# A change to a kernel

A Trainium2 kernel in raw Bass. Each change is traced through the code before it is run; then its result is given, and at the end why.

## The inputs

From the reference program:

~~~python
kernel_name = 'mk_adj_preln_d1_adj_r2_a31870'
_drawn_inputs = setup_inputs
def setup_inputs(seed: int=0):
    np.random.seed(seed)
    _w = jnp.asarray
    def _rec_inputs():
        import jax
        import jax.numpy as jnp
        _gk = jax.random.key(seed)
        x = -0.001547 + 1.001 * jax.random.normal(jax.random.fold_in(_gk, 1), (1354, 64), jnp.float32)
        _w = (1.0 + jnp.arange(1354, dtype=jnp.float32)) ** (-0.5)
        _w = _w / _w.mean()
        _pij = jnp.clip(0.0118168 * _w[:, None] * _w[None, :], 0.0, 1.0)
        _a = jax.random.uniform(jax.random.fold_in(_gk, 2), (1354, 1354)) < _pij
        _a = jnp.logical_or(_a, jnp.eye(1354, dtype=bool))
        _af = _a.astype(jnp.float32)
        _af = _af * jax.random.uniform(jax.random.fold_in(_gk, 3), (1354, 1354), jnp.float32, 0.05, 1)
        adj = _af
        return (x, adj)
    x, adj = _rec_inputs()
    def _L0_gnn_setup():
        import jax, jax.numpy as jnp
        import numpy as np
        def _laplacian(A):
            d = jnp.sum(A, axis=-1)
            dinv = 1.0 / jnp.sqrt(d)
            return A * dinv[:, None] * dinv[None, :]
        def _poly(A, theta):
            t = jax.nn.sigmoid(theta)
            N = A.shape[-1]
            P = jnp.eye(N, dtype=A.dtype)
            seg = P
            for i in range(theta.shape[0]):
                seg = seg @ A
                P = P + seg * t[i]
            return P
        key = jax.random.key(seed)
        k1, k2, k3, k4 = jax.random.split(key, 4)
        N, DIN, DOUT, K_CHEB = (2048, 64, 64, 2)
        return {'x': jax.random.normal(k1, (N, DIN), dtype=jnp.float32), 'A': jax.random.uniform(k2, (N, N), dtype=jnp.float32), 'theta': jax.random.normal(k3, (K_CHEB,), dtype=jnp.float32), 'W': jax.random.normal(k4, (DOUT, DIN), dtype=jnp.float32) / np.float32(np.sqrt(DIN)), 'b': jnp.zeros((DOUT,), dtype=jnp.float32), 'k': 4}
    _L0_gnn_all = _L0_gnn_setup()
    _L0_gnn_in = {k: v for k, v in _L0_gnn_all.items() if k in ('theta', 'W', 'b')}
    del _L0_gnn_all
    return {'x': x, 'adj': adj, 'L0_gnn_theta': _L0_gnn_in['theta'], 'L0_gnn_W': _L0_gnn_in['W'], 'L0_gnn_b': _L0_gnn_in['b']}
def setup_inputs(seed=0):
    import zlib
    import numpy as np
    out = dict(_drawn_inputs(seed))
    spreads = {'L0_gnn_b': (0.0, 0.1)}
    factors = {'L0_gnn_theta': 64.0}
    for name, (base, spread) in spreads.items():
        noise = np.random.default_rng([zlib.crc32(name.encode()), seed]).standard_normal(out[name].shape)
        drawn = base * np.exp(spread * noise) if base else spread * noise
        out[name] = jnp.asarray(drawn.astype(out[name].dtype))
    for name, factor in factors.items():
        out[name] = (out[name] * factor).astype(out[name].dtype)
    return out
~~~

## The kernel

This version passes the check below. Parts that the changes do not touch are left out, as marked.

~~~python
from contextlib import ExitStack
import concourse.bass as bass
from concourse import mybir
def poly_graph_kernel(nc, x, adj, theta, W, b, out):
    f32, f32r, bf16, u32 = mybir.dt.float32, mybir.dt.float32r, mybir.dt.bfloat16, mybir.dt.uint32
    ALU, ACT, AX = mybir.AluOpType, mybir.ActivationFunctionType, mybir.AxisListType
    P = 128
    N, F = x.shape
    FULL = N // P
    NT = FULL + 1
    LAST = N - FULL * P
    NP = NT * P
    KEEP = 4
    EPS = 1e-5
    CH = [(c, min(c + 512, N)) for c in range(0, N, 512)]
    BLK = [range(c, min(c + 4, NT)) for c in range(0, NT, 4)]
    NC = len(BLK)
    RING = 3
    XR = 3
    HEAD = 2
    def rows(k):
        return P if k < FULL else LAST
    ctx = ExitStack()
    with ctx:
        def sb(name, shape, dt=f32):
            return ctx.enter_context(nc.sbuf_tensor(name, shape, dt))
        def sem(name):
            return ctx.enter_context(nc.semaphore(name))
        A_hi = sb("A_hi", [P, NT, N], f32r)
        A_lo = sb("A_lo", [P, NT, N], f32r)
        L_hi = sb("L_hi", [P, 2, NP], f32r)
        L_lo = sb("L_lo", [P, 2, NP], f32r)
        LT = sb("LT", [P, NP])
        row_stage = sb("row_stage", [P, 2, N])
        stream = sb("stream", [P, RING, N])
        prod = sb("prod", [P, XR, N])
# ... lines 37 to 42 stand in the diff
        W_sb = sb("W_sb", [F, F])
        WT_sb = sb("WT_sb", [F, F])
        b_bc = sb("b_bc", [P, F])
        th = sb("th", [P, 2])
        t = sb("t", [P, 2])
        vec32 = sb("vec32", [P, 32])
        vec32T = sb("vec32T", [P, 32])
        deg = sb("deg", [P, NT])
        rdeg = sb("rdeg", [P, NT])
        s = sb("s", [P, NT])
        D = sb("D", [P, NT])
        yv = sb("yv", [P, NT])
        zv = sb("zv", [P, NT])
        deg2 = sb("deg2", [P, NT])
        w = sb("w", [P, NT])
        diag = sb("diag", [P, NT])
        c_col = sb("c_col", [P, NT])
        tmp = sb("tmp", [P, NT])
        mean = sb("mean", [P, NT])
        rstd = sb("rstd", [P, NT])
        top = sb("top", [P, 8])
        top2 = sb("top2", [P, 16])
# ... lines 65 to 92 stand in the diff
        deg_ready, rdeg_ready, s_ready = sem("deg_ready"), sem("rdeg_ready"), sem("s_ready")
# ... lines 94 to 100 stand in the diff
        rs_in, rs_sqrt, rs_step = sem("rs_in"), sem("rs_sqrt"), sem("rs_step")
        vec_col, vec_turned, vec_stored, vec_in = sem("vec_col"), sem("vec_turned"), sem("vec_stored"), sem("vec_in")
        mv_done = sem("mv_done")
        V_scaled, V_ready, top_ready, index_ready, weight_ready = (
            sem("V_scaled"), sem("V_ready"), sem("top_ready"), sem("index_ready"), sem("weight_ready"))
# ... lines 106 to 112 stand in the diff
        block = ctx.enter_context(nc.Block())
        @block.sync
        def _(sp):
            def load_stage(m):
                sp.dma_start(row_stage[0:rows(m), m % 2, :],
                             adj[m * P:m * P + rows(m), :]).then_inc(stage_in[m % 2], 16)
            def load_stream(n):
                k = streamed[n]
                if n >= RING:
                    old = n - RING
                    if old < MV1:
                        sp.wait_ge(lo_ready, streamed[old] + 1)
                    else:
                        sp.wait_ge(mv_done, old - MV1 + 1)
                sp.dma_start(stream[0:rows(k), n % RING, :],
                             adj[k * P:k * P + rows(k), :]).then_inc(stream_in[n % RING], 16)
            def broadcast_vector(v):
                sp.wait_ge(vec_turned, v + 1)
                for q in range(4):
                    sp.dma_start(vec_cells[q], vec32T[32 * q:32 * q + NT, :]).then_inc(vec_stored, 16)
                sp.wait_ge(vec_stored, 64 * (v + 1))
# ... lines 134 to 163 stand in the diff
            load_stage(FULL)
            sp.wait_ge(term_added, KEEP * FULL)
            sp.dma_start(out[0:FULL * P, :].rearrange("(k p) f -> p k f", p=P),
                         y_out[:, 0:FULL, :]).then_inc(out_stored, 16)
            sp.wait_ge(term_added, KEEP * NT)
            sp.dma_start(out[FULL * P:N, :], y_out[0:LAST, FULL, :]).then_inc(out_stored, 16)
            sp.wait_ge(out_stored, 32)
        @block.gpsimd
        def _(pool):
            nc.gpsimd.memset(y_out[:, FULL, :], 0.0).then_inc(x_padded, 1)
            nc.gpsimd.memset(ident[:, :], 0.0).then_inc(ident_zero, 1)
# ... lines 175 to 184 stand in the diff
                pool.sem_inc(gather_begun, 1)
                for j in range(KEEP):
                    nc.gpsimd.indirect_dma_start(
                        gathered[:, j, :], None, g_dram[:, :],
                        bass.IndirectOffsetOnAxis(ap=index[:, j:j + 1], axis=0)).then_inc(gather_in, 16)
            pool.wait_ge(index_ready, NT)
            for j in range(KEEP):
                nc.gpsimd.indirect_dma_start(
                    gathered[0:LAST, j, :], None, g_dram[:, :],
# ... lines 194 to 211 stand in the diff
                    src = row_stage[:, k, :]
                else:
                    n = k - HEAD
                    act.wait_ge(stream_in[n % RING], 16 * (n // RING + 1))
                    src = stream[0:rows(k), n % RING, :]
                if k:
# ... lines 218 to 281 stand in the diff
        def _(dve):
            v = nc.vector
            def rsqrt_newton(dst, src, step_sem, base):
                v.reciprocal(dst, dst).then_inc(step_sem, 1)
                dve.wait_ge(step_sem, base + 1)
                v.tensor_tensor(tmp[:, :], dst, dst, ALU.mult).then_inc(step_sem, 1)
                dve.wait_ge(step_sem, base + 2)
                v.tensor_tensor(tmp[:, :], tmp[:, :], src, ALU.mult).then_inc(step_sem, 1)
                dve.wait_ge(step_sem, base + 3)
                v.tensor_scalar(tmp[:, :], tmp[:, :], -0.5, 1.5, ALU.mult, ALU.add).then_inc(step_sem, 1)
                dve.wait_ge(step_sem, base + 4)
                v.tensor_tensor(dst, dst, tmp[:, :], ALU.mult).then_inc(step_sem, 1)
                dve.wait_ge(step_sem, base + 5)
# ... lines 295 to 300 stand in the diff
            dve.wait_ge(t_part, 1)
            v.reciprocal(t[:, :], t[:, :]).then_inc(t_ready, 1)
# ... lines 303 to 384 stand in the diff
                        dve.wait_ge(mv_done, NT * n + k)
                    v.tensor_tensor_reduce(out=V[0:rows(k), 0:N], in0=stream[0:rows(k), i % RING, :],
# ... lines 387 to 409 stand in the diff
            dve.wait_ge(rs_step, 14)
            v.tensor_tensor(diag[:, :], c_col[:, :], deg[:, :], ALU.mult).then_inc(rs_step, 1)
            turn_vector(2, c_col[:, :])
            dve.wait_ge(rs_step, 15)
            dve.wait_ge(vec_in, 48)
            def add_terms(r):
                dve.wait_ge(gather_in, 16 * KEEP * (r + 1))
                nr = P if not isinstance(r, int) else rows(r)
                yr = y_out[0:nr, :, :].rearrange("p k f -> p (k f)")[:, bass.ds(r * F, F)]
                for j in range(KEEP):
                    if j:
                        dve.wait_ge(term_added, KEEP * r + j)
                    v.scalar_tensor_tensor(yr, gathered[0:nr, j, :], weight[0:nr, j:j + 1], yr,
                                           ALU.mult, ALU.add).then_inc(term_added, 1)
            def rank(r, slot, previous=True):
                dve.wait_ge(U_copied, r + 1)
                v.tensor_tensor(V[:, 0:N], prod_flat[:, bass.ds(slot * N, N)], vec_bc[:, :],
                                ALU.mult).then_inc(V_scaled, 1)
                dve.wait_ge(V_scaled, r + 1)
                v.scalar_tensor_tensor(V[:, bass.ds(r * P, P)], ident[:, :], diag[:, bass.ds(r, 1)],
                                       V[:, bass.ds(r * P, P)], ALU.mult, ALU.add).then_inc(V_ready, 1)
                dve.wait_ge(V_ready, r + 1)
                if previous:
                    add_terms(r - 1)
                v.max(top[:, :], V[:, 0:N]).then_inc(top_ready, 1)
                dve.wait_ge(top_ready, r + 1)
                if previous:
                    dve.wait_ge(term_added, KEEP * r)
                v.tensor_scalar(weight[:, :], top[:, 0:KEEP], c_col[:, bass.ds(r, 1)], None,
                                ALU.mult).then_inc(weight_ready, 1)
                v.max_index(index[:, :], top[:, :], V[:, 0:N]).then_inc(index_ready, 1)
                dve.wait_ge(weight_ready, r + 1)
# ... lines 442 to 452 stand in the diff
                dve.wait_ge(tail_chunk, n + 1)
                v.tensor_tensor(V[0:LAST, c0:c1], U[r % 2][0:LAST, c0:c1], vec_bc[0:LAST, c0:c1],
                                ALU.mult).then_inc(V_scaled, 1)
                if n == 0:
                    add_terms(r - 1)
                if n == 1:
                    dve.wait_ge(V_scaled, r + 2)
                    v.max(top2[0:LAST, 0:8], V[0:LAST, 0:c1]).then_inc(top_ready, 1)
            dve.wait_ge(V_scaled, r + 3)
            v.scalar_tensor_tensor(V[0:LAST, r * P:N], ident[0:LAST, 0:LAST], diag[0:LAST, r:r + 1],
                                   V[0:LAST, r * P:N], ALU.mult, ALU.add).then_inc(V_ready, 1)
            dve.wait_ge(V_ready, r + 1)
            v.max(top2[0:LAST, 8:16], V[0:LAST, CH[-1][0]:N]).then_inc(top_ready, 1)
            dve.wait_ge(top_ready, r + 2)
            v.max(top[0:LAST, :], top2[0:LAST, :]).then_inc(top_ready, 1)
            dve.wait_ge(top_ready, r + 3)
            v.max_index(index[0:LAST, :], top[0:LAST, :], V[0:LAST, 0:N]).then_inc(index_ready, 1)
            v.tensor_scalar(weight[0:LAST, :], top[0:LAST, 0:KEEP], c_col[0:LAST, r:r + 1], None,
                            ALU.mult).then_inc(weight_ready, 1)
# ... lines 472 to 474 left out
        def _(pe):
            mm = nc.tensor
            def transpose_bank(m_slot, c, bank):
                for k in BLK[c]:
                    ins = mm.transpose(T[0:rows(k), bank, (k % 4) * P:(k % 4 + 1) * P],
                                       row_stage[:, m_slot, k * P:k * P + rows(k)], ident[:, :])
                return ins
            def three_passes(p, k, c0, c1, cols):
                kr = rows(k)
                o = U[p][0:cols, c0:c1]
                hi = L_hi[0:kr, p, k * P:k * P + cols]
                lo = L_lo[0:kr, p, k * P:k * P + cols]
                mm.matmul(o, lo, A_hi[0:kr, k, c0:c1], start=(k == 0), stop=False)
                mm.matmul(o, hi, A_lo[0:kr, k, c0:c1], start=False, stop=False)
# ... lines 489 to 543 stand in the diff
                    ins = three_passes(m % 2, k, c0, c1, LAST)
                ins.then_inc(tail_chunk, 1)
_INS = ["x", "adj", "L0_gnn_theta", "L0_gnn_W", "L0_gnn_b"]
def kernel(**inputs):
    import numpy as _np
    import concourse.bacc as _bacc
    from concourse import mybir as _mybir
    from concourse.bass_utils import run_bass_kernel_spmd as _run
    nc = _bacc.Bacc("TRN2", target_bir_lowering=False, num_devices=1)
    arrays, args = {}, []
# ... lines 554 to 561 left out
~~~

## The check

Each version is built for the chip and then run in the instruction-level simulator with its race detector on. The run must end, and the outputs must be finite and agree with the reference within bounds. A version can fail by a data race, a semaphore race, a deadlock, NaN or inf, wrong values, a read of memory that it has not written, or a refusal by the build. The simulator fills memory that was never written with NaN and refuses most reads of bytes that still belong to an earlier tile.

## Change 1, to the kernel above

~~~diff
--- before.py
+++ after.py
@@ -37,6 +37,7 @@
         V = sb("V", [P, NP])
         vec_bc = sb("vec_bc", [P, N])
         y_out = sb("y_out", [P, NT, F])
+        h = sb("h", [P, NT, F])
         ident = sb("ident", [P, P])
         t0_ident = sb("t0_ident", [P, P])
         gathered = sb("gathered", [P, KEEP, F])
@@ -65,28 +66,28 @@
         weight = sb("weight", [P, KEEP])
         index = sb("index", [P, 8], u32)
         xc = V[:, 0:NT * F].rearrange("p (k f) -> p k f", f=F)
-        h = V[:, NT * F:2 * NT * F].rearrange("p (k f) -> p k f", f=F)
         prod_flat = prod[:, :, :].rearrange("p a n -> p (a n)")
-        hT = prod_flat[0:F, 0:NP]
-        g_sb = prod_flat[:, NP:NP + NT * F].rearrange("p (k f) -> p k f", f=F)
+        hT = prod[0:F, 2, :]
         act_junk = prod[:, 2, :]
         head_LT = LT[:, 0:8 * P].rearrange("p (a m q) -> p a m q", m=2, q=P)
         U = [ctx.enter_context(nc.psum_tensor(f"U{i}", [P, 3 * 512], f32)) for i in range(2)]
         T = ctx.enter_context(nc.psum_tensor("T", [P, 2, 512], f32))
-        hT_ps = U[0][0:F, 0:NP]
-        WT_ps = U[1][0:F, 1024:1024 + F]
+        hT_ps = U[1][0:F, 0:N]
+        WT_ps = U[1][0:F, 3 * 512 - F:3 * 512]
         g_ps = U[1][:, 0:NT * F].rearrange("p (k f) -> p k f", f=F)
         g_dram = nc.dram_tensor("g_scratch", [N, F], f32).ap()
         vec_dram = nc.dram_tensor("vec_scratch", [NP], f32).ap()
         vec_cells = vec_dram.rearrange("(k b q) -> b k q", b=4, q=32)
         stage_in = [sem(f"stage_in{i}") for i in range(2)]
         stream_in = [sem(f"stream_in{i}") for i in range(RING)]
-        x_in, small_in = sem("x_in"), sem("small_in")
+        x_in, theta_in, small_in = sem("x_in"), sem("theta_in"), sem("small_in")
         x_padded = sem("x_padded")
         ident_zero, ident_ready = sem("ident_zero"), sem("ident_ready")
         cleared = sem("cleared")
         th_exp, t_part, t_ready, t0i_ready = sem("th_exp"), sem("t_part"), sem("t_ready"), sem("t0i_ready")
-        ln_step, ln_sqrt_in, ln_sqrt, h_ready = sem("ln_step"), sem("ln_sqrt_in"), sem("ln_sqrt"), sem("h_ready")
+        ln_sum, ln_mean, ln_step, ln_centered = sem("ln_sum"), sem("ln_mean"), sem("ln_step"), sem("ln_centered")
+        ln_var, ln_sqrt_in, ln_sqrt, ln_newton, ln_rstd, h_ready = (
+            sem("ln_var"), sem("ln_sqrt_in"), sem("ln_sqrt"), sem("ln_newton"), sem("ln_rstd"), sem("h_ready"))
         hT_made, hT_copied, g_made, g_copied, g_stored = (
             sem("hT_made"), sem("hT_copied"), sem("g_made"), sem("g_copied"), sem("g_stored"))
         xb_ready = sem("xb_ready")
@@ -94,7 +95,6 @@
         hi_ready, lo_ready = sem("hi_ready"), sem("lo_ready")
         T_made, T_used = sem("T_made"), sem("T_used")
         hd_scaled, hd_diag, hd_Lhi, hd_Llo = sem("hd_scaled"), sem("hd_diag"), sem("hd_Lhi"), sem("hd_Llo")
-        LT_cleared = sem("LT_cleared")
         LT_scaled, LT_ready, Lhi_ready, Llo_ready = (
             sem("LT_scaled"), sem("LT_ready"), sem("Lhi_ready"), sem("Llo_ready"))
         U_done, U_copied, tail_chunk = sem("U_done"), sem("U_copied"), sem("tail_chunk")
@@ -106,7 +106,7 @@
         gather_begun, gather_in, term_added = sem("gather_begun"), sem("gather_in"), sem("term_added")
         out_stored = sem("out_stored")
         def T_count(m, c):
-            return 3 * m + c - 2
+            return 3 * m + c - 1
         streamed = list(range(HEAD, NT)) + list(range(NT)) * 2
         MV1 = NT - HEAD
         MV2 = MV1 + NT
@@ -134,30 +134,28 @@
                 sp.dma_start(vec_bc[:, :], vec_dram[0:N].partition_broadcast(P)).then_inc(vec_in, 16)
             load_stage(0)
             load_stage(1)
-            for n in range(MV1):
+            for n in range(MV1 + 1):
                 load_stream(n)
-            for n in range(MV1, MV1 + RING):
-                load_stream(n)
-            broadcast_vector(0)
             sp.wait_ge(lo_ready, HEAD)
-            sp.wait_ge(T_made, NC)
+            sp.wait_ge(T_made, NC + 1)
             load_stage(2)
             load_stage(3)
-            for n in range(MV1 + RING, MV2 + RING):
+            broadcast_vector(0)
+            for n in range(MV1 + 1, MV2 + RING):
                 load_stream(n)
-                if n == MV2:
+                if n == MV1 + 5:
                     sp.wait_ge(T_made, T_count(2, NC - 1))
                     load_stage(4)
+                if n == MV1 + 8:
+                    sp.wait_ge(T_made, T_count(3, NC - 1))
+                    load_stage(5)
             broadcast_vector(1)
             for n in range(MV2 + RING, len(streamed)):
                 load_stream(n)
-                if n == MV2 + RING + 2:
-                    sp.wait_ge(T_made, T_count(3, NC - 1))
-                    load_stage(5)
             broadcast_vector(2)
             with sp.Fori(3, FULL // 2) as pair:
                 for i in range(2):
-                    sp.wait_ge(T_made, 6 * pair + 3 * (i - 2))
+                    sp.wait_ge(T_made, 6 * pair + (3 * i - 5))
                     sp.dma_start(row_stage[:, i, :],
                                  adj[bass.ds((2 * pair + i) * P, P), :]).then_inc(stage_in[i], 16)
             sp.wait_ge(T_made, T_count(FULL - 2, NC - 1))
@@ -175,10 +173,24 @@
             pool.wait_ge(ident_zero, 1)
             nc.gpsimd.affine_select(out=ident[:, :], in_=ident[:, :], compare_op=ALU.not_equal, fill=1.0,
                                     base=0, pattern=[[-1, P]], channel_multiplier=1).then_inc(ident_ready, 1)
+            pool.wait_ge(x_in, 32)
+            mean_bc = mean[:, :].unsqueeze(2).to_broadcast([P, NT, F])
+            rstd_bc = rstd[:, :].unsqueeze(2).to_broadcast([P, NT, F])
+            pool.wait_ge(ln_mean, 1)
+            nc.gpsimd.tensor_tensor(xc, y_out[:, :, :], mean_bc, ALU.subtract).then_inc(ln_step, 1)
+            pool.wait_ge(ln_step, 1)
+            nc.gpsimd.tensor_tensor(h[:, :, :], xc, xc, ALU.mult).then_inc(ln_centered, 1)
+            nc.gpsimd.tensor_scalar(xc, xc, 0.0, None, ALU.max).then_inc(ln_step, 1)
+            pool.wait_ge(small_in, 32)
+            nc.gpsimd.tensor_tensor(y_out[:, :, :], y_out[:, :, :],
+                                    b_bc[:, :].unsqueeze(1).to_broadcast([P, NT, F]), ALU.add).then_inc(xb_ready, 1)
+            pool.wait_ge(ln_step, 2)
+            pool.wait_ge(ln_rstd, 1)
+            nc.gpsimd.tensor_tensor(h[:, :, :], xc, rstd_bc, ALU.mult).then_inc(h_ready, 1)
             pool.wait_ge(g_copied, 1)
             pool.dma_start(g_dram[0:FULL * P, :].rearrange("(k p) f -> p k f", p=P),
-                           g_sb[:, 0:FULL, :]).then_inc(g_stored, 16)
-            pool.dma_start(g_dram[FULL * P:N, :], g_sb[0:LAST, FULL, :]).then_inc(g_stored, 16)
+                           h[:, 0:FULL, :]).then_inc(g_stored, 16)
+            pool.dma_start(g_dram[FULL * P:N, :], h[0:LAST, FULL, :]).then_inc(g_stored, 16)
             pool.wait_ge(g_stored, 32)
             with pool.Fori(0, FULL) as r:
                 pool.wait_ge(index_ready, r + 1)
@@ -194,18 +206,9 @@
                     bass.IndirectOffsetOnAxis(ap=index[0:LAST, j:j + 1], axis=0)).then_inc(gather_in, 16)
         @block.scalar
         def _(act):
-            act.wait_ge(x_padded, 1)
-            act.dma_start(y_out[:, 0:FULL, :], x[0:FULL * P, :].rearrange("(k p) f -> p k f", p=P)).then_inc(x_in, 16)
-            act.dma_start(y_out[0:LAST, FULL, :], x[FULL * P:N, :]).then_inc(x_in, 16)
-            act.dma_start(th[:, :], theta.partition_broadcast(P)).then_inc(small_in, 16)
-            act.dma_start(b_bc[:, :], b.partition_broadcast(P)).then_inc(small_in, 16)
-            act.dma_start(W_sb[:, :], W).then_inc(small_in, 16)
-            act.wait_ge(small_in, 48)
+            act.dma_start(th[:, :], theta.partition_broadcast(P)).then_inc(theta_in, 16)
+            act.wait_ge(theta_in, 16)
             nc.scalar.activation(t[:, :], th[:, :], ACT.Exp, scale=-1.0).then_inc(th_exp, 1)
-            act.wait_ge(ln_sqrt_in, 1)
-            nc.scalar.activation(rstd[:, :], mean[:, :], ACT.Sqrt).then_inc(ln_sqrt, 1)
-            act.wait_ge(hT_made, 1)
-            nc.scalar.activation(hT, hT_ps, ACT.Copy).then_inc(hT_copied, 1)
             def row_sum(k):
                 if k < HEAD:
                     act.wait_ge(stage_in[k], 16)
@@ -218,64 +221,103 @@
                     act.wait_ge(deg_ready, k)
                 nc.scalar.activation(act_junk[0:rows(k), :], src, ACT.Copy,
                                      accum_out=deg[0:rows(k), k:k + 1]).then_inc(deg_ready, 1)
+            def head_scale(k, m0, m1, count):
+                kr = rows(k)
+                nc.scalar.activation(head_LT[0:kr, k % 4, m0:m1, :], T[0:kr, m0:m1, (k % 4) * P:(k % 4 + 1) * P],
+                                     ACT.Copy, scale=s[0:kr, k:k + 1]).then_inc(hd_scaled, 1)
+                act.wait_ge(hd_scaled, count)
+            def head_high(k, m0, m1):
+                kr = rows(k)
+                nc.scalar.activation(L_hi[0:kr, m0:m1, k * P:(k + 1) * P], head_LT[0:kr, k % 4, m0:m1, :],
+                                     ACT.Copy).then_inc(hd_Lhi, 1)
             act.wait_ge(cleared, 1)
             row_sum(0)
+            act.wait_ge(T_made, 1)
+            act.wait_ge(s_ready, 1)
+            head_scale(0, 0, 1, 1)
+            act.wait_ge(hd_diag, 1)
+            head_high(0, 0, 1)
+            act.wait_ge(T_made, 2)
+            head_scale(0, 1, 2, 2)
+            head_high(0, 1, 2)
             row_sum(1)
-            for k in range(NT):
-                kr = rows(k)
+            act.wait_ge(x_padded, 1)
+            act.dma_start(y_out[:, 0:FULL, :], x[0:FULL * P, :].rearrange("(k p) f -> p k f", p=P)).then_inc(x_in, 16)
+            act.dma_start(y_out[0:LAST, FULL, :], x[FULL * P:N, :]).then_inc(x_in, 16)
+            act.dma_start(b_bc[:, :], b.partition_broadcast(P)).then_inc(small_in, 16)
+            act.dma_start(W_sb[:, :], W).then_inc(small_in, 16)
+            for k in range(1, NT):
                 if k % 4 == 0:
-                    act.wait_ge(T_made, k // 4 + 1)
+                    act.wait_ge(T_made, k // 4 + 2)
+                if k + 1 < NT:
+                    row_sum(k + 1)
                 act.wait_ge(s_ready, k + 1)
                 if k >= 4:
-                    act.wait_ge(hd_Llo, k - 3)
-                scaled = nc.scalar.activation(head_LT[0:kr, k % 4, :, :],
-                                              T[0:kr, :, (k % 4) * P:(k % 4 + 1) * P], ACT.Copy,
-                                              scale=s[0:kr, k:k + 1])
-                scaled.then_inc(hd_scaled, 1)
-                if k + 2 < NT:
-                    row_sum(k + 2)
-                act.wait_ge(hd_scaled, k + 1)
+                    act.wait_ge(hd_Llo, k - 2)
+                head_scale(k, 0, 2, k + 2)
                 if k < HEAD:
                     act.wait_ge(hd_diag, k + 1)
                 if k % 4 == 3 or k == NT - 1:
                     act.sem_inc(T_used, 1)
-                nc.scalar.activation(L_hi[0:kr, :, k * P:(k + 1) * P], head_LT[0:kr, k % 4, :, :],
-                                     ACT.Copy).then_inc(hd_Lhi, 1)
-            act.wait_ge(rs_in, 1)
-            nc.scalar.activation(D[:, :], deg[:, :], ACT.Sqrt).then_inc(rs_sqrt, 1)
-            def transpose_scaled(m, p, bank0):
+                head_high(k, 0, 2)
+                if k == 6:
+                    act.wait_ge(ln_sqrt_in, 1)
+                    nc.scalar.activation(rstd[:, :], mean[:, :], ACT.Sqrt).then_inc(ln_sqrt, 1)
+                if k == NT - 2:
+                    act.wait_ge(rs_in, 1)
+                    nc.scalar.activation(D[:, :], deg[:, :], ACT.Sqrt).then_inc(rs_sqrt, 1)
+            def scale_bank(c, bank):
+                for k in BLK[c]:
+                    ins = nc.scalar.activation(LT[0:rows(k), k * P:(k + 1) * P],
+                                               T[0:rows(k), bank, (k % 4) * P:(k % 4 + 1) * P],
+                                               ACT.Copy, scale=s[0:rows(k), k:k + 1])
+                return ins
+            def scale_tile(m, bank0):
+                act.wait_ge(Llo_ready, m - 3 + NC)
                 for c in range(NC):
-                    act.wait_ge(T_made, 3 * m + (c - 2))
-                    for k in BLK[c]:
-                        ins = nc.scalar.activation(LT[0:rows(k), k * P:(k + 1) * P],
-                                                   T[0:rows(k), (bank0 + c) % 2, (k % 4) * P:(k % 4 + 1) * P],
-                                                   ACT.Copy, scale=s[0:rows(k), k:k + 1])
-                    ins.then_inc(T_used, 1)
+                    act.wait_ge(T_made, 3 * m + (c - 1))
+                    scale_bank(c, (bank0 + c) % 2).then_inc(T_used, 1)
+            def high_tile(m, p):
                 act.wait_ge(LT_ready, m - 1)
+                act.wait_ge(U_done, m - 1)
                 nc.scalar.activation(L_hi[:, p, :], LT[:, :], ACT.Copy).then_inc(Lhi_ready, 1)
             def copy_product(m, p, slot):
                 act.wait_ge(U_done, m + 1)
-                nc.scalar.activation(prod[:, slot, :] if isinstance(slot, int) else
-                                     prod_flat[:, bass.ds(slot * N, N)],
+                nc.scalar.activation(prod_flat[:, bass.ds(slot * N, N)],
                                      U[p][:, 0:N], ACT.Copy).then_inc(U_copied, 1)
-            act.wait_ge(LT_cleared, 1)
-            act.wait_ge(U_done, 1)
-            transpose_scaled(2, 0, 0)
-            act.wait_ge(g_stored, 32)
-            copy_product(0, 0, 0)
-            for m in (2, 3):
-                copy_product(m - 1, (m - 1) % 2, m - 1)
-                act.wait_ge(Llo_ready, m - 1)
-                transpose_scaled(m + 1, (m + 1) % 2, (m + 1) % 2)
+            for c in range(NC):
+                act.wait_ge(hd_Llo, (10, 12, 12)[c])
+                act.wait_ge(T_made, T_count(2, c))
+                scale_bank(c, c % 2).then_inc(T_used, 1)
+                act.wait_ge(T_used, NC + c + 1)
+                if c == 0:
+                    act.wait_ge(LT_ready, 1)
+                if c == NC - 1:
+                    act.wait_ge(U_done, 1)
+                cols = slice(BLK[c][0] * P, (BLK[c][-1] + 1) * P)
+                nc.scalar.activation(L_hi[:, 0, cols], LT[:, cols], ACT.Copy).then_inc(Lhi_ready, 1)
+                if c == 0:
+                    copy_product(0, 0, 0)
+            copy_product(1, 1, 1)
+            scale_tile(3, 1)
+            act.wait_ge(hT_made, 1)
+            nc.scalar.activation(hT, hT_ps, ACT.Copy).then_inc(hT_copied, 1)
+            nc.scalar.activation(WT_sb[:, :], WT_ps, ACT.Copy).then_inc(hT_copied, 1)
+            high_tile(3, 1)
+            act.wait_ge(g_made, 1)
+            nc.scalar.activation(h[:, :, :], g_ps, ACT.Copy).then_inc(g_copied, 1)
+            scale_tile(4, 0)
+            high_tile(4, 0)
+            copy_product(2, 0, 2)
             act.wait_ge(rs_in, 2)
             nc.scalar.activation(w[:, :], deg2[:, :], ACT.Sqrt).then_inc(rs_sqrt, 1)
             with act.Fori(2, FULL // 2) as pair:
                 for i in range(2):
                     m = 2 * pair
+                    scale_tile(m + (i + 1), (i + 1) % 2)
+                    high_tile(m + (i + 1), (i + 1) % 2)
                     act.wait_ge(V_scaled, m + (i - 3))
                     copy_product(m + (i - 1), (i + 1) % 2, (m + (i - 1)) % XR)
-                    act.wait_ge(Llo_ready, m + (i - 1))
-                    transpose_scaled(m + (i + 1), (i + 1) % 2, (i + 1) % 2)
             act.wait_ge(V_scaled, FULL - 3)
             copy_product(FULL - 1, 1, (FULL - 1) % XR)
         @block.vector
@@ -295,6 +337,7 @@
             v.memset(vec32[:, :], 0.0)
             v.memset(yv[:, :], 0.0)
             v.memset(zv[:, :], 0.0)
+            v.memset(LT[:, FULL * P:NP], 0.0)
             v.memset(deg[:, :], 1.0).then_inc(cleared, 1)
             dve.wait_ge(th_exp, 1)
             v.tensor_scalar_add(t[:, :], t[:, :], 1.0).then_inc(t_part, 1)
@@ -303,82 +346,94 @@
             dve.wait_ge(t_ready, 1)
             dve.wait_ge(ident_ready, 1)
             v.tensor_scalar(t0_ident[:, :], ident[:, :], t[:, 0:1], None, ALU.mult).then_inc(t0i_ready, 1)
-            dve.wait_ge(x_in, 32)
-            v.reduce_sum(mean[:, :], y_out[:, :, :], AX.X).then_inc(ln_step, 1)
-            dve.wait_ge(ln_step, 1)
-            v.tensor_scalar(mean[:, :], mean[:, :], 1.0 / F, None, ALU.mult).then_inc(ln_step, 1)
-            dve.wait_ge(ln_step, 2)
-            v.tensor_tensor(xc, y_out[:, :, :], mean[:, :].unsqueeze(2).to_broadcast([P, NT, F]),
-                            ALU.subtract).then_inc(ln_step, 1)
-            dve.wait_ge(ln_step, 3)
-            v.tensor_tensor(h, xc, xc, ALU.mult).then_inc(ln_step, 1)
-            dve.wait_ge(ln_step, 4)
-            v.reduce_sum(mean[:, :], h, AX.X).then_inc(ln_step, 1)
-            dve.wait_ge(ln_step, 5)
-            v.tensor_scalar(mean[:, :], mean[:, :], 1.0 / F, EPS, ALU.mult, ALU.add).then_inc(ln_sqrt_in, 1)
-            dve.wait_ge(ln_sqrt_in, 1)
-            dve.wait_ge(ln_sqrt, 1)
-            rsqrt_newton(rstd[:, :], mean[:, :], ln_step, 5)
-            v.scalar_tensor_tensor(h, xc, 0.0, rstd[:, :].unsqueeze(2).to_broadcast([P, NT, F]),
-                                   ALU.max, ALU.mult).then_inc(h_ready, 1)
-            dve.wait_ge(small_in, 48)
-            v.tensor_tensor(y_out[:, :, :], y_out[:, :, :], b_bc[:, :].unsqueeze(1).to_broadcast([P, NT, F]),
-                            ALU.add).then_inc(xb_ready, 1)
-            dve.wait_ge(hT_made, 1)
-            v.tensor_copy(WT_sb[:, :], WT_ps).then_inc(hT_copied, 1)
-            for k in range(NT):
-                kr = rows(k)
+            def source(k):
+                return row_stage[:, k, :] if k < HEAD else stream[0:rows(k), (k - HEAD) % RING, :]
+            def high(k):
                 if k < HEAD:
                     dve.wait_ge(stage_in[k], 16)
-                    src = row_stage[:, k, :]
                 else:
-                    n = k - HEAD
-                    dve.wait_ge(stream_in[n % RING], 16 * (n // RING + 1))
-                    src = stream[0:kr, n % RING, :]
-                v.tensor_copy(A_hi[0:kr, k, :], src).then_inc(hi_ready, 1)
+                    dve.wait_ge(stream_in[(k - HEAD) % RING], 16 * ((k - HEAD) // RING + 1))
+                v.tensor_copy(A_hi[0:rows(k), k, :], source(k)).then_inc(hi_ready, 1)
+            def low(k):
+                dve.wait_ge(hi_ready, k + 1)
+                v.tensor_tensor(A_lo[0:rows(k), k, :], source(k), A_hi[0:rows(k), k, :].bitcast(f32),
+                                ALU.subtract).then_inc(lo_ready, 1)
+            def scale_of(k):
                 dve.wait_ge(deg_ready, k + 1)
                 v.reciprocal(rdeg[:, k:k + 1], deg[:, k:k + 1]).then_inc(rdeg_ready, 1)
                 dve.wait_ge(rdeg_ready, k + 1)
                 v.tensor_scalar(s[:, k:k + 1], rdeg[:, k:k + 1], t[:, 1:2], None, ALU.mult).then_inc(s_ready, 1)
-                dve.wait_ge(hi_ready, k + 1)
-                v.tensor_tensor(A_lo[0:kr, k, :], src, A_hi[0:kr, k, :].bitcast(f32),
-                                ALU.subtract).then_inc(lo_ready, 1)
-                if k == 1:
-                    dve.wait_ge(g_made, 1)
-                    v.tensor_copy(g_sb[:, :, :], g_ps).then_inc(g_copied, 1)
-                if k < HEAD:
-                    dve.wait_ge(hd_scaled, k + 1)
-                    dve.wait_ge(t0i_ready, 1)
-                    v.tensor_tensor(head_LT[:, k, k, :], head_LT[:, k, k, :], t0_ident[:, :],
-                                    ALU.add).then_inc(hd_diag, 1)
-                dve.wait_ge(hd_Lhi, k + 1)
-                v.tensor_tensor(L_lo[0:kr, :, k * P:(k + 1) * P], head_LT[0:kr, k % 4, :, :],
-                                L_hi[0:kr, :, k * P:(k + 1) * P].bitcast(f32), ALU.subtract).then_inc(hd_Llo, 1)
-            dve.wait_ge(hd_Llo, NT)
-            v.memset(LT[:, FULL * P:NP], 0.0).then_inc(LT_cleared, 1)
-            v.tensor_scalar(deg[:, :], deg[:, :], 1.0, None, ALU.mult).then_inc(rs_in, 1)
-            dve.wait_ge(rs_sqrt, 1)
-            rsqrt_newton(D[:, :], deg[:, :], rs_step, 0)
+            def head_diagonal(k, count):
+                dve.wait_ge(hd_scaled, count)
+                v.tensor_tensor(head_LT[:, k, k, :], head_LT[:, k, k, :], t0_ident[:, :], ALU.add).then_inc(hd_diag, 1)
+            def head_low(k, m0, m1, count):
+                dve.wait_ge(hd_Lhi, count)
+                kr = rows(k)
+                v.tensor_tensor(L_lo[0:kr, m0:m1, k * P:(k + 1) * P], head_LT[0:kr, k % 4, m0:m1, :],
+                                L_hi[0:kr, m0:m1, k * P:(k + 1) * P].bitcast(f32), ALU.subtract).then_inc(hd_Llo, 1)
             def turn_vector(n, col):
                 v.tensor_copy(vec32[:, 0:NT], col).then_inc(vec_col, 1)
                 dve.wait_ge(vec_col, n + 1)
                 if n >= 1:
                     dve.wait_ge(vec_stored, 64 * n)
                 v.transpose(vec32T[:, :], vec32[:, :]).then_inc(vec_turned, 1)
-            def split_L(m, p):
+            dve.wait_ge(t0i_ready, 1)
+            high(0)
+            scale_of(0)
+            low(0)
+            head_diagonal(0, 1)
+            head_low(0, 0, 1, 1)
+            high(1)
+            head_low(0, 1, 2, 2)
+            scale_of(1)
+            low(1)
+            head_diagonal(1, 3)
+            for k in range(1, NT):
+                if k + 1 < NT:
+                    high(k + 1)
+                    scale_of(k + 1)
+                head_low(k, 0, 2, k + 2)
+                if k + 1 < NT:
+                    low(k + 1)
+                if k == 4:
+                    dve.wait_ge(x_in, 32)
+                    v.reduce_sum(mean[:, :], y_out[:, :, :], AX.X).then_inc(ln_sum, 1)
+                    dve.wait_ge(ln_sum, 1)
+                    v.tensor_scalar(mean[:, :], mean[:, :], 1.0 / F, None, ALU.mult).then_inc(ln_mean, 1)
+                if k == 6:
+                    dve.wait_ge(ln_centered, 1)
+                    v.reduce_sum(mean[:, :], h[:, :, :], AX.X).then_inc(ln_var, 1)
+                    dve.wait_ge(ln_var, 1)
+                    v.tensor_scalar(mean[:, :], mean[:, :], 1.0 / F, EPS, ALU.mult, ALU.add).then_inc(ln_sqrt_in, 1)
+                if k == 7:
+                    dve.wait_ge(ln_sqrt_in, 1)
+                    dve.wait_ge(ln_sqrt, 1)
+                    rsqrt_newton(rstd[:, :], mean[:, :], ln_newton, 0)
+                    dve.sem_inc(ln_rstd, 1)
+                if k == NT - 2:
+                    v.tensor_scalar(deg[:, :], deg[:, :], 1.0, None, ALU.mult).then_inc(rs_in, 1)
+                    dve.wait_ge(rs_sqrt, 1)
+                    rsqrt_newton(D[:, :], deg[:, :], rs_step, 0)
+                    turn_vector(0, D[:, :])
+            def add_diagonal(m):
                 dve.wait_ge(T_used, 3 * m)
                 v.tensor_tensor(LT[:, bass.ds(m * P, P)], LT[:, bass.ds(m * P, P)], t0_ident[:, :],
                                 ALU.add).then_inc(LT_ready, 1)
-                dve.wait_ge(Lhi_ready, m - 1)
-                v.tensor_tensor(L_lo[:, p, :] if isinstance(p, int) else L_lo_flat[:, bass.ds(p * NP, NP)],
-                                LT[:, :],
-                                L_hi[:, p, :].bitcast(f32) if isinstance(p, int) else
+            def low_L(m, p):
+                dve.wait_ge(Lhi_ready, m - 2 + NC)
+                v.tensor_tensor(L_lo_flat[:, bass.ds(p * NP, NP)], LT[:, :],
                                 L_hi_flat[:, bass.ds(p * NP, NP)].bitcast(f32),
+                                ALU.subtract).then_inc(Llo_ready, 1)
+            def low_L2(c):
+                cols = slice(BLK[c][0] * P, (BLK[c][-1] + 1) * P)
+                dve.wait_ge(Lhi_ready, c + 1)
+                v.tensor_tensor(L_lo[:, 0, cols], LT[:, cols], L_hi[:, 0, cols].bitcast(f32),
                                 ALU.subtract).then_inc(Llo_ready, 1)
             L_lo_flat = L_lo[:, :, :].rearrange("p a n -> p (a n)")
             L_hi_flat = L_hi[:, :, :].rearrange("p a n -> p (a n)")
-            def times_vector(n, dst):
-                for k in range(NT):
+            def times_vector(n, dst, k0, k1):
+                dve.wait_ge(vec_in, 16 * (n + 1))
+                for k in range(k0, k1):
                     i = (MV1, MV2)[n] + k
                     dve.wait_ge(stream_in[i % RING], 16 * (i // RING + 1))
                     if NT * n + k:
@@ -387,23 +442,33 @@
                                            in1=vec_bc[0:rows(k), :], scale=1.0, scalar=0.0,
                                            op0=ALU.mult, op1=ALU.add,
                                            accum_out=dst[0:rows(k), k:k + 1]).then_inc(mv_done, 1)
-                dve.wait_ge(mv_done, NT * (n + 1))
-            turn_vector(0, D[:, :])
-            split_L(2, 0)
-            dve.wait_ge(vec_in, 16)
-            times_vector(0, yv)
+            dve.wait_ge(T_used, NC + 1)
+            v.tensor_tensor(LT[:, 2 * P:3 * P], LT[:, 2 * P:3 * P], t0_ident[:, :], ALU.add).then_inc(LT_ready, 1)
+            low_L2(0)
+            low_L2(1)
+            dve.wait_ge(h_ready, 1)
+            times_vector(0, yv, 0, 1)
+            low_L2(2)
+            times_vector(0, yv, 1, 5)
+            add_diagonal(3)
+            times_vector(0, yv, 5, 8)
+            low_L(3, 1)
+            times_vector(0, yv, 8, NT)
+            dve.wait_ge(mv_done, NT)
             v.tensor_tensor(tmp[:, :], s[:, :], yv[:, :], ALU.mult).then_inc(rs_step, 1)
             dve.wait_ge(rs_step, 6)
             turn_vector(1, tmp[:, :])
-            split_L(3, 1)
-            dve.wait_ge(vec_in, 32)
-            times_vector(1, zv)
+            times_vector(1, zv, 0, 5)
+            add_diagonal(4)
+            times_vector(1, zv, 5, 6)
+            low_L(4, 0)
+            times_vector(1, zv, 6, NT)
+            dve.wait_ge(mv_done, 2 * NT)
             v.scalar_tensor_tensor(deg2[:, :], yv[:, :], t[:, 0:1], zv[:, :], ALU.mult, ALU.add).then_inc(rs_step, 1)
             dve.wait_ge(rs_step, 7)
             v.tensor_tensor(deg2[:, :], deg2[:, :], D[:, :], ALU.mult).then_inc(rs_step, 1)
             dve.wait_ge(rs_step, 8)
             v.tensor_scalar_add(deg2[:, :], deg2[:, :], 1.0).then_inc(rs_in, 1)
-            split_L(4, 0)
             dve.wait_ge(rs_sqrt, 2)
             rsqrt_newton(w[:, :], deg2[:, :], rs_step, 8)
             v.tensor_tensor(c_col[:, :], D[:, :], w[:, :], ALU.mult).then_inc(rs_step, 1)
@@ -442,11 +507,13 @@
                 dve.wait_ge(index_ready, r + 1)
             rank(0, 0, previous=False)
             with dve.Fori(0, 3) as i:
+                add_diagonal(i + 5)
                 rank(2 * i + 1, (2 * i + 1) % XR)
-                split_L(i + 5, (i + 1) % 2)
+                low_L(i + 5, (i + 1) % 2)
                 rank(2 * i + 2, (2 * i + 2) % XR)
             with dve.Fori(7, FULL) as r:
-                split_L(r + 1, (r + 1) % 2)
+                add_diagonal(r + 1)
+                low_L(r + 1, (r + 1) % 2)
                 rank(r, r % XR)
             r = FULL
             for n, (c0, c1) in enumerate(CH):
@@ -489,55 +556,72 @@
                 return mm.matmul(o, hi, A_hi[0:kr, k, c0:c1], start=False, stop=(k == NT - 1))
             pe.wait_ge(ident_ready, 1)
             pe.wait_ge(stage_in[0], 16)
-            transpose_bank(0, 0, 0)
-            pe.wait_ge(small_in, 48)
-            mm.transpose(WT_ps, W_sb[:, :], ident[0:F, 0:F])
-            pe.wait_ge(h_ready, 1)
-            for k in range(NT):
-                ins = mm.transpose(hT_ps[:, k * P:(k + 1) * P], h[:, k, :], ident[:, :])
-            ins.then_inc(hT_made, 1)
+            transpose_bank(0, 0, 0).then_inc(T_made, 1)
             pe.wait_ge(stage_in[1], 16)
             transpose_bank(1, 0, 1).then_inc(T_made, 1)
-            pe.wait_ge(hT_copied, 2)
-            for k in range(NT):
-                ins = mm.matmul(g_ps[:, k, :], hT[:, k * P:(k + 1) * P], WT_sb[:, :], start=True, stop=True)
-            ins.then_inc(g_made, 1)
             for k in range(NT):
                 if k in (3, 7):
                     pe.wait_ge(T_used, k // 4 + 1)
                     transpose_bank(0, k // 4 + 1, 0)
                     transpose_bank(1, k // 4 + 1, 1).then_inc(T_made, 1)
+                if k == NT - 1:
+                    pe.wait_ge(stage_in[0], 32)
+                    pe.wait_ge(T_used, NC)
+                    transpose_bank(0, 0, 0).then_inc(T_made, 1)
+                    transpose_bank(0, 1, 1).then_inc(T_made, 1)
                 pe.wait_ge(lo_ready, k + 1)
-                pe.wait_ge(hd_Llo, k + 1)
-                if k == 0:
-                    pe.wait_ge(g_copied, 1)
                 for m in range(HEAD):
+                    if k == 0:
+                        pe.wait_ge(hd_Llo, m + 1)
+                    elif m == 0:
+                        pe.wait_ge(hd_Llo, k + 2)
                     for c0, c1 in CH:
                         ins = three_passes(m, k, c0, c1, P)
                     if k == NT - 1:
                         ins.then_inc(U_done, 1)
-            pe.wait_ge(stage_in[0], 32)
-            for c in range(NC):
-                pe.wait_ge(T_used, NC + max(c - 1, 0))
-                transpose_bank(0, c, c % 2).then_inc(T_made, 1)
-            def multiply(m, p):
-                pe.wait_ge(Llo_ready, m - 1)
+            pe.wait_ge(T_used, NC + 1)
+            transpose_bank(0, 2, 0).then_inc(T_made, 1)
+            def transpose_h():
+                pe.wait_ge(U_copied, 2)
+                pe.wait_ge(h_ready, 1)
+                for k in range(NT):
+                    mm.transpose(hT_ps[:, k * P:k * P + rows(k)], h[0:rows(k), k, :], ident[0:rows(k), 0:rows(k)])
+                pe.wait_ge(small_in, 32)
+                mm.transpose(WT_ps, W_sb[:, :], ident[0:F, 0:F]).then_inc(hT_made, 1)
+            def multiply_h():
+                pe.wait_ge(hT_copied, 2)
+                for k in range(NT):
+                    ins = mm.matmul(g_ps[0:rows(k), k, :], hT[:, k * P:k * P + rows(k)], WT_sb[:, :],
+                                    start=True, stop=True)
+                ins.then_inc(g_made, 1)
+            def multiply(m, p, first=False):
+                if not first:
+                    pe.wait_ge(Llo_ready, m - 2 + NC)
                 pe.wait_ge(U_copied, m - 1)
                 for n, (c0, c1) in enumerate(CH):
                     for k in range(NT):
+                        if first and n == 0 and k % 4 == 0:
+                            pe.wait_ge(Llo_ready, k // 4 + 1)
                         ins = three_passes(p, k, c0, c1, P)
+                        for c in {(0, 0): (0, 1), (0, 6): (2,)}.get((n, k), ()):
+                            if c == 0:
+                                pe.wait_ge(stage_in[1 - p], 8 * m + (16 if p == 0 else 24))
+                            pe.wait_ge(T_used, 3 * m + (c - 1))
+                            transpose_bank(1 - p, c, (1 - p + c) % 2).then_inc(T_made, 1)
+                    if first and n == 0:
+                        transpose_h()
+                    if first and n == 1:
+                        multiply_h()
                     if n == len(CH) - 1:
                         ins.then_inc(U_done, 1)
-                    for c in ((0, 1), (2,), ())[n]:
-                        if c == 0:
-                            pe.wait_ge(stage_in[1 - p], 8 * m + (16 if p == 0 else 24))
-                        pe.wait_ge(T_used, 3 * m + (c - 1))
-                        transpose_bank(1 - p, c, (1 - p + c) % 2).then_inc(T_made, 1)
-            with pe.Fori(1, FULL // 2) as pair:
+            multiply(2, 0, first=True)
+            pe.wait_ge(g_copied, 1)
+            multiply(3, 1)
+            with pe.Fori(2, FULL // 2) as pair:
                 multiply(2 * pair, 0)
                 multiply(2 * pair + 1, 1)
             m = FULL
-            pe.wait_ge(Llo_ready, m - 1)
+            pe.wait_ge(Llo_ready, m - 2 + NC)
             pe.wait_ge(U_copied, m - 1)
             for c0, c1 in CH:
                 for k in range(NT):
~~~

### Trace

1. The diff in order.
 - Buffers: new `h` [128,11,64]. `hT` moves to `prod` slot 2, `hT_ps` to U[1] columns 0:1354, `WT_ps` to U[1] columns 1472:1536. `g_sb` goes.
 - Semaphores: `theta_in` and several `ln_*` arrive, `LT_cleared` goes, `T_count` becomes 3m+c-1.
 - sp: stage, stream and broadcast order.
 - Pool: takes most layer-norm work, stores g from `h`.
 - Scalar: new head order, tile 2 by banks, a `scale_tile`/`high_tile` split, and a loop that puts both before `copy_product`.
 - Vector: head order, `add_diagonal`/`low_L`, split `times_vector`, rank loops.
 - PE: new head, h work inside `multiply(2)`, loop from pair 2.

2. Sizes: N=1354, FULL=10, NT=11, LAST=74, NP=1408, NC=3. Does `h` still fit? In bytes per partition: A 119152, L 22528, LT 5632, row_stage 10832, stream and prod 32496, V 5632, vec_bc 5416, y_out and h 5632, identities 1024, gathered 1024, W/WT/b 768, th and t 16, vec32 pair 256, thirteen [P,11] columns 572, top/weight/index 144. The sum is 211124. The Trainium skill's SBUF page gives about 208 KiB usable, 212992. About 1.8 KB remain; rounding each tensor to 32 bytes adds about 400.

3. Layer norm on Pool. `xc` waits `ln_mean`, the square waits `ln_step` 1, and the last multiply waits `ln_step` 2 and `ln_rstd`. The vector engine reduces `h` after `ln_centered`, and `ln_rstd` follows the final Newton wait, so the overwrite of `h` comes after that reduction. `xc` lives in V; `times_vector` first writes V after `h_ready`. No Pool operand is in PSUM. `small_in` now counts two loads, 32, and theta has its own semaphore.

4. Is the h path in PSUM safe? `transpose_h` waits `U_copied` 2, so product 1 has left U[1]. `multiply_h` waits `hT_copied` 2 before it overwrites the banks, and `multiply(3,1)` follows `g_copied`. The scalar copy of `g_ps` reads partitions 74 to 127 of block 10, which no g matmul writes; product 1 wrote them earlier, so they are finite, and `g_dram[FULL * P:N, :]` takes only `h[0:LAST, FULL, :]`. Slot 2 of `prod` gets product 2 after `g_made`. These close.

5. `T_made` counts: 2 after the first two transposes, 3 and 4 at k=3 and 7, 5 and 6 at k=10, 7 for tile 2 bank c=2. `T_count(2,0)=5` and `T_count(2,2)=7` agree. `T_used` reaches 3 over the head, 6 after tile 2, 9 after tile 3. In `multiply(2)` the c=2 transpose waits 3*2+1=7, tile 3's first bank. That comes from `scale_tile(3,1)`, which needs `Llo_ready` 3 from `low_L2(2)`; that needs `Lhi_ready` 3, and `U_done` 1 is already set. No cycle there.

6. sp: n=14 loads stage 4 after `T_made` 7, n=17 loads stage 5 after `T_made` 10; pair 3 waits 13 and 16, equal to `T_count(4,2)` and `T_count(5,2)`. Stream slot reuse is covered by `lo_ready` and `mv_done`, since `scale_of(k)` waits `deg_ready` before `low(k)`. This closes.

7. Does the new scalar loop order still match the rank loops? The loop runs, for pair 2..4 and i 0..1, `scale_tile(t)`, `high_tile(t)`, then `act.wait_ge(V_scaled, m + (i - 3))` and `copy_product(t-2)`, with t=2*pair+i+1. So product t-2 is copied only after tile t's `high_tile`, which waits `act.wait_ge(LT_ready, m - 1)`, the diagonal of tile t.
 Vector side: `add_diagonal(i + 5)`, `rank(2 * i + 1, ...)`, `low_L(i + 5, ...)`, `rank(2 * i + 2, ...)` for i=0,1,2.
 - i=0: diagonal 5 sets `LT_ready` 4. Ranks 1 and 2 need `U_copied` 2 and 3; products 0 to 2 were copied before the loop. `low_L(5)` sets `Llo_ready` 6.
 - Scalar, pair 2 i=0: tile 5 passes with `LT_ready` 4, then product 3 is copied, `U_copied` 4.

8. Middle trip, i=1: `add_diagonal(6)` needs `T_used` 18. `scale_tile(6)` waits `Llo_ready` 6, met, and `T_made` from `multiply(5)`, which waits `U_copied` 4, met. `LT_ready` becomes 5 and rank 3 has `U_copied` 4. `high_tile(6)` passes, `V_scaled` 2 is met, product 4 is copied, `U_copied` 5. `low_L(6)` follows and rank 4 goes through with `U_copied` 5.

9. Last trip, i=2: `add_diagonal(7)` sets `LT_ready` 6. Scalar pair 3 i=0 finishes `high_tile(7)`, then copies product 5, `U_copied` 6; rank 5 passes; `low_L(7)` sets `Llo_ready` 8. Next the vector engine enters rank 6: `dve.wait_ge(U_copied, r + 1)` asks for 7, which only `copy_product(6)` gives. Scalar pair 3 i=1 has t=8: `scale_tile(8)` waits `Llo_ready` 8, met, then `high_tile(8)` waits `LT_ready` 7 ahead of `copy_product(6)`.

10. Can anything else raise `LT_ready` to 7? Its increments are tile 2's direct add and `add_diagonal` for 3, 4, 5, 6, 7: six. The seventh is `add_diagonal(8)`, in `with dve.Fori(7, FULL) as r`, after rank 6 on the same queue. Can anything else raise `U_copied`? Only `copy_product` increments it, behind the scalar wait. Both queues run in order (the Trainium skill's TensorE page calls ACT and DVE strict FIFO), so each waits on the other's later instruction. The old loop copied product 6 before it transposed tile 8, so its rank 6 did not need tile 8's diagonal.

11. Weighing: the cycle depends on counts, not timing, so every schedule meets it. SBUF space is the nearest earlier hazard and it adds up below the limit; the moved h path is ordered by its waits. The forecast is a hang, with the vector engine at `U_copied` 7 and the scalar engine at `LT_ready` 7.

Verdict before the run: it deadlocks (chance of passing: 4 in 100).

### Result

The version deadlocked.

~~~text
DeadlockException: Deadlock detected!
simulate(): machine quiescent with 5 timeline(s) still parked — deadlock:
  Core 0: DVE waits for ACT, ACT waits for DVE.
  The program has branches, so an instruction said to be still to come may never run.
  Core 0: DVE is stuck at I-2020 (FusedRegOps, just before kernel.py:491): U_copied (Sem148) is 6 and must be >= 7. ACT I-472 (Activation, kernel.py:286) adds 1 on each pass of its loop, and ACT is stuck in that loop at I-497; 2 more instructions would add to it.
  Core 0: ACT is stuck at I-497 (EventSemaphore, just before kernel.py:283): LT_ready (Sem144) is 6 and must be >= 7. DVE I-827 (TensorTensor, kernel.py:420) adds 1 on each pass of its loop, and DVE is stuck in that loop at I-2020; 1 more instruction would add to it.
  Core 0: SP is stuck at I-178 (DMACopy, kernel.py:164): term_added (Sem165) is 20 and must be >= 40. DVE I-872 (TensorScalarPtr, kernel.py:487) adds 1 on each pass of its loop, and DVE is stuck in that loop at I-2020; 19 more instructions would add to it.
  Core 0: PE is stuck at I-1630 (RegisterAlu, just before kernel.py:554): Llo_ready (Sem146) is 8 and must be >= 9. DVE I-899 (TensorTensor, kernel.py:424) adds 1 on each pass of its loop, and DVE is stuck in that loop at I-2020; 1 more instruction would add to it.
  Core 0: PL is stuck at I-213 (EventSemaphore, just before kernel.py:199): index_ready (Sem161) is 6 and must be >= 7. DVE I-893 (MaxIndex, kernel.py:505) adds 1 on each pass of its loop, and DVE is stuck in that loop at I-2020; 3 more instructions would add to it.
~~~

## Trying a fix

Steps 9 and 10 found it: the vector engine parks at `U_copied` 6 of 7, the scalar engine at `LT_ready` 6 of 7. Product 6 must be copied without tile 8's diagonal; placing `copy_product` between `scale_tile` and `high_tile` supplies that, and the rank loops stay.

~~~diff
--- before.py
+++ after.py
@@ -316,7 +316,7 @@
                     m = 2 * pair
                     scale_tile(m + (i + 1), (i + 1) % 2)
-                    high_tile(m + (i + 1), (i + 1) % 2)
                     act.wait_ge(V_scaled, m + (i - 3))
                     copy_product(m + (i - 1), (i + 1) % 2, (m + (i - 1)) % XR)
+                    high_tile(m + (i + 1), (i + 1) % 2)
             act.wait_ge(V_scaled, FULL - 3)
             copy_product(FULL - 1, 1, (FULL - 1) % XR)
~~~

`scale_tile(8)` needs `Llo_ready` 8 and transposes from `multiply(7)`, both available, so product 6 reaches rank 6 and `add_diagonal(8)` follows. Tiles 9 and 10 close likewise: products 7 and 8 precede their `high_tile`. The new `V_scaled` wait ahead of `high_tile` asks only for rank t-5, already queued before the matching `low_L`. No buffer or count changes. The remaining risk is a fault in the last ranks or tail, which the hang kept from running. Chance of passing: 88 in 100.

The patched version passed the check.

The run confirms that all ranks and the tail end without a hang or a race; the patched version was not run on a chip. The patch cures the cycle and keeps `scale_tile` ahead of `copy_product`, giving up only `high_tile`'s place before the copy. "Product 6 must be copied without tile 8's diagonal" is too strong: placing `add_diagonal(8)` and `low_L(8)` before rank 6 would also break the cycle there, but ranks 7 and 8 would then hang in the same way unless the diagonals of tiles 9 and 10 came before them too.

## Why change 1 failed

The deciding rule is the order on two in-order queues: an increment cannot free a wait if it stands behind an instruction that itself needs what follows that wait. It comes from the code's counts, plus the Trainium skill's strict FIFO for ACT and DVE. Before the change, the copy ahead of the next tile's work protected the two-rank trips. A chip would hang too (not run), since no timing breaks the cycle.

The trace in hindsight. The forecast before the first run was right. Steps 7, 9 and 10 decided it and hold: step 7 set tile t's diagonal against product t-2, step 9 reached rank 6, and step 10 counted six `LT_ready` increments. The message's PE wait for `Llo_ready` 9 fits `multiply(8)`. The space sum of 211124 bytes recounts, and the program was built, which settles that doubt. The h path and stream reuse met no complaint, and the patched version ran to the end, so the check found no second fault behind the hang. No deciding step rested on a left-out line.

To carry over. When a change reorders two actions on one in-order engine, recount, in every trip of the loops that wait on either action, the last included, whether each wait's increment can still be reached without anything queued behind that wait, also by way of a third engine.
